# A change to a kernel

A Trainium2 kernel in Tile for eight cores. Each change is traced through the code before it is run; then its result is given, and at the end why.

## The inputs

From the reference program:

~~~python
kernel_name = 'mk_xattn_seq_d1_seqx_r4_59430a'
~~~

The reference program's inputs, by name, type and shape, before any split over the cores:

~~~text
x: bfloat16 [32, 128, 512]
ctx_2048: bfloat16 [32, 128, 512]
mask_1x1xSxS2_fc1: bfloat16 [1, 1, 128, 128]
mask_Bx1xSxS2_ff1: bfloat16 [32, 1, 128, 128]
L0_xattn_ln1_s: bfloat16 [512]
L0_xattn_ln1_b: bfloat16 [512]
L0_xattn_w_qkv: bfloat16 [512, 1536]
L0_xattn_b_qkv: bfloat16 [1536]
L0_xattn_w_ao: bfloat16 [512, 512]
L0_xattn_b_ao: bfloat16 [512]
L0_xattn_ln2_s: bfloat16 [512]
L0_xattn_ln2_b: bfloat16 [512]
L0_xattn_w_q: bfloat16 [512, 512]
L0_xattn_b_q: bfloat16 [512]
L0_xattn_w_kv: bfloat16 [512, 1024]
L0_xattn_b_kv: bfloat16 [1024]
L0_xattn_w_co: bfloat16 [512, 512]
L0_xattn_b_co: bfloat16 [512]
L0_xattn_ln3_s: bfloat16 [512]
L0_xattn_ln3_b: bfloat16 [512]
L0_xattn_w1: bfloat16 [512, 2048]
L0_xattn_b1: bfloat16 [2048]
L0_xattn_w2: bfloat16 [2048, 512]
L0_xattn_b2: bfloat16 [512]
~~~

## The kernel

This version passes the check below.

~~~python
import concourse.bass as bass
import concourse.tile as tile
from concourse import mybir
from concourse.masks import make_identity
from concourse.replica_groups import get_dma_mask_from_physical, logical_to_physical_core_id
F32 = mybir.dt.float32
BF = mybir.dt.bfloat16
A = mybir.AluOpType
AF = mybir.ActivationFunctionType
P = 128
H = 512
NH = 16
HD = 32
NB = 4
C4 = 4
EPS = 1e-5
SHIFT = 10000.0
INV = 1.0 / (HD ** 0.5)
_SH = ("core_a", "core_b", "hbm")
def input_shard_spec():
    return {
        "x": (_SH, None, None),
        "ctx_2048": (_SH, None, None),
        "mask_Bx1xSxS2_ff1": (_SH, None, None, None),
    }
ROWS = [[("L0_xattn_ln1_s", 4), ("L0_xattn_ln1_b", 4), ("L0_xattn_b_qkv", 12)],
        [("L0_xattn_ln2_s", 4), ("L0_xattn_ln2_b", 4), ("L0_xattn_ln3_s", 4), ("L0_xattn_ln3_b", 4), ("L0_xattn_b_q", 4),
         ("L0_xattn_b_kv", 8), ("L0_xattn_b1", 16)]]
class _Buf:
    def __init__(self, tag, bufs, make):
        self.tag, self.bufs, self.make = tag, bufs, make
        self.users, self.tile, self.given = [], None, False
class _Op:
    __slots__ = ("eng", "cost", "fn", "deps", "allocs", "prio", "start", "end", "left", "succ", "lat")
class _Plan:
    def __init__(self):
        self.ops, self.last_w, self.readers = [], {}, {}
        self.prio = 0
    def add(self, eng, cost, fn, rd=(), wr=(), after=(), lat=0.0):
        op = _Op()
        op.eng, op.cost, op.fn, op.prio, op.start, op.lat = eng, cost, fn, (self.prio, len(self.ops)), None, lat
        deps, op.allocs = set(after), []
        for k in (*rd, *wr):
            b = k[0] if isinstance(k, tuple) and isinstance(k[0], _Buf) else k
            if isinstance(b, _Buf):
                if b not in op.allocs:
                    op.allocs.append(b)
                    b.users.append(op)
        for k in rd:
            deps.update(self.last_w.get(k, ()))
            self.readers.setdefault(k, []).append(op)
        for k in wr:
            deps.update(self.last_w.get(k, ()))
            deps.update(self.readers.pop(k, ()))
            self.last_w[k] = [op]
        deps.discard(op)
        op.deps = deps
        self.ops.append(op)
        return op
    def emit(self):
        free, given, order = {}, {}, []
        dma_free = 0.0
        for op in self.ops:
            op.succ = []
        for op in self.ops:
            op.left = len(op.deps)
            for d in op.deps:
                d.succ.append(op)
        ready = [op for op in self.ops if not op.left]
        while ready:
            best = {}
            for op in ready:
                t = free.get(op.eng, 0.0)
                blocked = False
                for d in op.deps:
                    t = max(t, d.end if d.eng == op.eng else d.end + 0.2)
                for b in op.allocs:
                    if b.given:
                        continue
                    if b.tag == "mm" and any(d.start is None for u in b.users for d in u.deps if d not in b.users):
                        blocked = True
                        break
                    g = given.get(b.tag, [])
                    if len(g) >= b.bufs:
                        for u in g[-b.bufs].users:
                            if u.start is None:
                                blocked = True
                                break
                            t = max(t, u.end + (0.0 if u.eng == op.eng else 0.2))
                    if blocked:
                        break
                if blocked:
                    continue
                best.setdefault(op.eng, []).append((t, op))
            if not best:
                def nm(o): return f"{o.prio[0]}.{o.eng}.{o.cost:.2f}"
                L=[]
                for op in ready:
                    for b in op.allocs:
                        g=given.get(b.tag,[])
                        if not b.given and len(g)>=b.bufs:
                            L.append(nm(op)+" wants "+b.tag+" held until "+str([nm(u)+"("+",".join(nm(d) for d in u.deps if d.start is None)+")" for u in g[-b.bufs].users if u.start is None]))
                raise AssertionError("\n".join(L))
            assert best
            pick = None
            for eng, cand in best.items():
                t0 = max(min(t for t, _ in cand), free.get(eng, 0.0))
                t, op = min(((t, op) for t, op in cand if t <= t0 + 0.03), key=lambda c: c[1].prio)
                if pick is None or t < pick[0]:
                    pick = (t, op)
            t, op = pick
            op.start = t
            free[op.eng] = t + op.cost
            op.end = t + op.cost
            if op.lat:
                dma_free = max(dma_free, t + 1.0) + op.lat
                op.end = dma_free + 0.9
            for b in op.allocs:
                if not b.given:
                    b.given = True
                    given.setdefault(b.tag, []).append(b)
            order.append(op)
            ready.remove(op)
            for n in op.succ:
                n.left -= 1
                if not n.left:
                    ready.append(n)
        assert len(order) == len(self.ops)
        order.sort(key=lambda o: o.start)
        import collections
        bz=collections.Counter()
        for o in order: bz[o.eng]+=o.cost
        print("PLAN end", max(o.end for o in order), dict(bz))
        st=collections.OrderedDict()
        for o in order: st.setdefault(o.prio[0],[]).append(o)
        for p in sorted(st): print(p, "%.1f-%.1f"%(st[p][0].start,max(o.end for o in st[p])), end="; ")
        print()
        for op in order:
            for b in op.allocs:
                b.tile = b.tile or b.make()
            op.fn()
def kernel(tc, ins, outs):
    nc = tc.nc
    x_d, e_d = ins["x"], ins["ctx_2048"]
    W = {k[len("L0_xattn_"):]: v for k, v in ins.items() if k.startswith("L0_xattn_")}
    out_d = outs[0]
    import contextlib
    with contextlib.ExitStack() as es:
        const = es.enter_context(tc.tile_pool(name="const", bufs=1))
        work = es.enter_context(tc.tile_pool(name="work", bufs=2))
        psS = es.enter_context(tc.tile_pool(name="psS", bufs=1, space=bass.MemoryType.PSUM))
        psM = es.enter_context(tc.tile_pool(name="psM", bufs=4, space=bass.MemoryType.PSUM))
        plan = _Plan()
        add = plan.add
        COL = 0.55e-3
        def buf(tag, shape, dtype, bufs):
            return _Buf(tag, bufs, lambda: work.tile(shape, dtype, name=tag, bufs=bufs))
        def mm(shape=(P, H), dtype=F32):
            return _Buf("mm", 4, lambda: psM.tile(list(shape), dtype, name="mm"))
        ident = const.tile([P, P], BF, name="ident")
        mhalf = const.tile([P, 1], F32, name="mhalf")
        hund = const.tile([P, H], BF, name="hund")
        sv1 = [const.tile([P, NH, HD + 1], BF, name=f"sv{b}") for b in range(NB)]
        cv1 = [const.tile([P, NH, HD + 1], BF, name=f"cv{b}") for b in range(NB)]
        add("Pool", 0.6, lambda: make_identity(nc, ident[:]), wr=["ident"])
        add("Pool", 0.1, lambda: nc.gpsimd.memset(mhalf[:], -0.5), wr=["mhalf"])
        add("DVE", 0.6, lambda: nc.vector.memset(hund[:], 100.0), wr=["hund"])
        def ones():
            for t in (*sv1, *cv1):
                nc.vector.memset(t[:, :, HD:HD + 1], 1.0)
        add("DVE", 0.2, ones, wr=["ones"])
        def warm():
            wps = psS.tile([P, H], F32, name="S0")
            for i in range(9):
                nc.tensor.matmul(wps[:], lhsT=hund[:, 0:P], rhs=hund[:], start=True, stop=True)
        add("PE", 4.0, warm, rd=["hund"])
        xt = const.tile([P, NB, H], BF, name="xt")
        enc = const.tile([P, NB, H], BF, name="enc")
        encT = const.tile([P, C4, NB, P], BF, name="encT")
        off = {}
        vrows = []
        for k, rows in enumerate(ROWS):
            n_rows = sum(n for _, n in rows)
            vrows.append((const.tile([n_rows, P], BF, name=f"vrow{k}"), const.tile([P, n_rows], F32, name=f"vcol{k}"), n_rows))
            r = 0
            for name, n in rows:
                off[name[len("L0_xattn_"):]] = (k, r)
                r += n
        def col(name, i, n=1):
            k, o = off[name]
            return vrows[k][1][:, o + i:o + i + n]
        def row_load(k, name, n, q):
            r = off[name[len("L0_xattn_"):]][1]
            q.dma_start(out=vrows[k][0][r:r + n, :], in_=ins[name].rearrange("(n p) -> n p", p=P))
        def load(mb, fn, key, eng="SP", cost=0.4, after=()):
            add(eng, cost, fn, wr=[key], lat=mb * 3.15, after=after)
        late = []
        def x_load(b):
            load(0.125, lambda: nc.sync.dma_start(out=xt[:, b, :], in_=x_d[b]), ("x", b))
        x_load(0)
        for name, n in ROWS[0]:
            load(0.01, lambda name=name, n=n: row_load(0, name, n, nc.scalar), name, "ACT")
        w_t = {}
        def w_load(key, name, lo, c0, c1, kc, n):
            t = w_t.get(key)
            if t is None:
                t = w_t[key] = const.tile([P, kc, n], BF, name="w_" + key)
            src = W[name].rearrange("(c p) n -> p c n", p=P)
            return t, src
        def w_piece(key, name, lo=0, after=()):
            t, src = w_load(key, name, lo, 0, C4, C4, H)
            load(0.5, lambda: nc.sync.dma_start(out=t[:], in_=src[:, :, lo:lo + H]), key, after=after)
        def w1_piece(i, after=()):
            t, src = w_load("w1", "w1", 0, 0, C4, C4, 4 * H)
            load(0.5, lambda: nc.sync.dma_start(out=t[:, :, i * H:(i + 1) * H], in_=src[:, :, i * H:(i + 1) * H]), ("w1", i), after=after)
        def w2_piece(i, after=()):
            t, src = w_load("w2", "w2", 0, 0, C4, 16, H)
            load(0.5, lambda: nc.sync.dma_start(out=t[:, 4 * i:4 * i + 4, :], in_=src[:, 4 * i:4 * i + 4, :]), ("w2", i), after=after)
        load(0.5, lambda: nc.sync.dma_start(out=enc[:], in_=e_d[:].rearrange("b p f -> p b f")), "enc")
        w_piece("ck", "w_kv", 0)
        w_piece("sq", "w_qkv", 0)
        w_piece("sk", "w_qkv", H)
        x_load(1)
        w_piece("sv", "w_qkv", 2 * H)
        x_load(2)
        x_load(3)
        w_piece("cv", "w_kv", H)
        w_piece("ao", "w_ao")
        mself = const.tile([P, P], BF, name="mself")
        mcross = const.tile([P, NB, P], BF, name="mcross")
        bcast = {}
        def bcast_load(name):
            t = bcast[name] = const.tile([P, H], BF, name=name + "_bc")
            load(0.12, lambda: nc.gpsimd.dma_start(out=t[:], in_=W[name][:].unsqueeze(0).to_broadcast([P, H])), name + "_bc", "Pool", 0.6)
        bq = {n: const.tile([P, 4], F32, name=n + "_s") for n in ("b_qkv", "b_q")}
        def vec_table(k, bname):
            vrow, vcol, n_rows = vrows[k]
            t = mm((P, n_rows), BF)
            add("PE", 0.1, lambda: nc.tensor.transpose(t.tile[:], vrow[:], ident[0:n_rows, 0:n_rows]),
                rd=["ident"] + [name for name, _ in ROWS[k]], wr=[t])
            def fin():
                nc.vector.tensor_copy(vcol[:], t.tile[:])
                nc.vector.tensor_single_scalar(out=bq[bname][:], in_=col(bname, 0, 4), scalar=INV, op=A.mult)
            add("DVE", 0.3, fin, rd=[t], wr=[f"vcol{k}"])
        def layernorm_T(src, src_key, names, vk, dst, dst_key):
            mv, st, rs = buf("mv", [P, 2], F32, 4), buf("st", [P, 6], F32, 4), buf("rs", [P, 1], F32, 4)
            xn = buf("xn", [P, H], BF, 2)
            def stats():
                nc.vector.bn_stats(st.tile[:], src())
                nc.vector.bn_aggr(mv.tile[:], st.tile[:])
            add("DVE", 0.75, stats, rd=[src_key], wr=[st, mv])
            def rstd():
                nc.gpsimd.tensor_scalar(out=rs.tile[:], in0=mv.tile[:, 1:2], scalar1=EPS, scalar2=1.0, op0=A.add, op1=A.mult)
                nc.gpsimd.tensor_tensor(out=rs.tile[:], in0=rs.tile[:], in1=mhalf[:], op=A.pow)
            add("Pool", 0.75, rstd, rd=[mv, "mhalf"], wr=[rs])
            add("DVE", 0.33, lambda: nc.vector.tensor_scalar(out=xn.tile[:], in0=src(), scalar1=mv.tile[:, 0:1], scalar2=rs.tile[:],
                                                             op0=A.subtract, op1=A.mult), rd=[src_key, mv, rs], wr=[xn])
            pt = mm((P, C4, P), BF)
            def tr():
                for c in range(C4):
                    nc.tensor.transpose(pt.tile[:, c, :], xn.tile[:, c * P:(c + 1) * P], ident[:])
            add("PE", 4 * P * COL, tr, rd=[xn, "ident"], wr=[pt])
            def g_dve():
                for c in (0, 2):
                    nc.vector.tensor_scalar(out=dst(c), in0=pt.tile[:, c, :], scalar1=col(names[0], c), scalar2=col(names[1], c),
                                            op0=A.mult, op1=A.add)
            def g_act():
                for c in (1, 3):
                    nc.scalar.activation(out=dst(c), in_=pt.tile[:, c, :], func=AF.Identity, bias=col(names[1], c), scale=col(names[0], c))
            add("DVE", 0.4, g_dve, rd=[pt, vk], wr=[dst_key + (0,)])
            add("ACT", 0.55, g_act, rd=[pt, vk], wr=[dst_key + (1,)])
        def proj_T(out, w, w_key, lhs, lhs_keys, evac):
            ps = mm((P, C4, P))
            def mms():
                for j in range(4):
                    for c in range(C4):
                        nc.tensor.matmul(ps.tile[:, j, :], lhsT=w_t[w][:, c, j * P:(j + 1) * P], rhs=lhs(c), start=(c == 0), stop=(c == C4 - 1))
            add("PE", 16 * P * COL, mms, rd=[w, *lhs_keys], wr=[ps])
            if evac[0] == "q":
                def ev():
                    nc.vector.scalar_tensor_tensor(out=out.tile[:], in0=ps.tile[:], scalar=INV,
                                                   in1=bq[evac[1]][:].unsqueeze(2).to_broadcast([P, C4, P]), op0=A.mult, op1=A.add)
                add("DVE", 0.65, ev, rd=[ps, evac[2]], wr=[out])
            else:
                def ev():
                    for j in range(4):
                        nc.scalar.activation(out=out.tile[:, j, :], in_=ps.tile[:, j, :], func=AF.Identity, bias=col(evac[1], 4 + j), scale=1.0)
                add("ACT", 1.0, ev, rd=[ps, evac[2]], wr=[out])
        def proj_V(dst, dst_key, w, lhs, lhs_keys, eng):
            ps = mm()
            def mms():
                for c in range(C4):
                    nc.tensor.matmul(ps.tile[:], lhsT=lhs(c), rhs=w_t[w][:, c, :], start=(c == 0), stop=(c == C4 - 1))
            add("PE", 4 * H * COL, mms, rd=[w, *lhs_keys], wr=[ps])
            def ev():
                src = ps.tile[:].rearrange("p (h d) -> p h d", d=HD)
                if eng == "ACT":
                    nc.scalar.copy(dst[:, :, 0:HD], src)
                else:
                    nc.vector.tensor_copy(dst[:, :, 0:HD], src)
            add(eng, 0.55, ev, rd=[ps, "ones"], wr=[dst_key])
        def fold_bias(dst, dst_key, bname, lo, w, b, vk):
            bvb = buf("bvb", [P, C4, P], BF, 1)
            add("DVE", 0.35, lambda: nc.vector.tensor_copy(bvb.tile[:], col(bname, lo, C4).unsqueeze(2).to_broadcast([P, C4, P])),
                rd=[vk], wr=[bvb])
            ps = mm()
            def mms():
                for c in range(C4):
                    nc.tensor.matmul(ps.tile[:], lhsT=bvb.tile[:, c, :], rhs=w_t[w][:, c, :], start=(c == 0), stop=(c == C4 - 1))
            add("PE", 4 * H * COL, mms, rd=[bvb, w], wr=[ps])
            add("DVE", 0.6, lambda: nc.vector.tensor_tensor(out=dst[:], in0=ps.tile[:], in1=bcast[b][:], op=A.add), rd=[ps, b + "_bc"], wr=[dst_key])
        def attention(qT, q_key, kT, k_key, v1, v_key, mask, mask_key, w, dst, resid, exp_after=()):
            exps = []
            S = [_Buf(f"S{g}", 1, lambda g=g: psS.tile([P, 4, P], F32, name=f"S{g}")) for g in range(4)]
            def scores():
                for g in range(4):
                    nc.tensor.matmul(S[g].tile[:].rearrange("p c k -> p (c k)"), lhsT=hund[32 * g:32 * g + 1, 0:P], rhs=hund[32 * g:32 * g + 1, :],
                                     start=True, stop=False, tile_position=(32 * g, 0), skip_group_check=True)
                for c in range(4):
                    for g in range(4):
                        nc.tensor.matmul(S[g].tile[:, c, :], lhsT=qT(g, c), rhs=kT(g, c), start=False, stop=(c == 3),
                                         tile_position=(32 * g, 0), skip_group_check=True)
            add("PE", 0.8, scores, rd=["hund", q_key, k_key], wr=S)
            nm, mx = buf("nm", [P, 16], F32, 2), buf("mx", [P, 16], F32, 2)
            Pt, PT = buf("Pt", [P, 4, 4, P], BF, 2), buf("PT", [P, 4, 4, P], BF, 2)
            for g in range(4):
                T = buf("T", [P, 4, P], F32, 4)
                def masked(g=g, T=T):
                    for c in range(4):
                        hh = 4 * g + c
                        nc.vector.tensor_tensor_reduce(out=T.tile[:, c, :], in0=S[g].tile[:, c, :], in1=mask, op0=A.mult, op1=A.max,
                                                       scale=1.0, scalar=-3e38, accum_out=mx.tile[:, hh:hh + 1])
                    if g % 2 == 1:
                        nc.vector.tensor_single_scalar(out=nm.tile[:, 4 * g:4 * g + 4], in_=mx.tile[:, 4 * g:4 * g + 4], scalar=-1.0, op=A.mult)
                add("DVE", 0.85 + 0.08 * (g % 2), masked, rd=[S[g], mask_key], wr=[T, (mx, g), (nm, g)])
                if g % 2 == 0:
                    add("Pool", 1.0, lambda g=g, T=T: nc.gpsimd.tensor_tensor(
                        out=T.tile[:], in0=T.tile[:], in1=mx.tile[:, 4 * g:4 * g + 4].unsqueeze(2).to_broadcast([P, 4, P]), op=A.subtract),
                        rd=[(mx, g)], wr=[T])
                    e = add("ACT", 0.53, lambda g=g, T=T: nc.scalar.activation(out=Pt.tile[:, g], in_=T.tile[:], func=AF.Exp, scale=1.0),
                            rd=[T], wr=[(Pt, g)], after=exp_after)
                else:
                    def ex(g=g, T=T):
                        for c in range(4):
                            hh = 4 * g + c
                            nc.scalar.activation(out=Pt.tile[:, g, c, :], in_=T.tile[:, c, :], func=AF.Exp, bias=nm.tile[:, hh:hh + 1], scale=1.0)
                    e = add("ACT", 1.18, ex, rd=[T, (nm, g)], wr=[(Pt, g)], after=exp_after)
                exps.append(e)
                if g % 2 == 1:
                    tr = add("SP", 1.15, lambda g=g: nc.sync.dma_start_transpose(PT.tile[:, g - 1:g + 1].rearrange("p g c q -> p (g c) q"),
                                                                           Pt.tile[:, g - 1:g + 1].rearrange("p g c q -> p (g c q)")),
                        rd=[(Pt, g - 1), (Pt, g)], wr=[(PT, g // 2)], lat=0.9)
                    if late:
                        late.pop(0)([tr])
            ctx = buf("ctx", [P, H], BF, 2)
            for gp in range(2):
                o, rec = mm((P, 8, HD + 1)), buf("rec", [P, 8], F32, 4)
                def pv(gp=gp, o=o):
                    for i in range(8):
                        g, c = 2 * gp + i // 4, i % 4
                        nc.tensor.matmul(o.tile[:, i, :], lhsT=PT.tile[:, g, c, :], rhs=v1[:, 4 * c + g, :], start=True, stop=True)
                add("PE", 0.4, pv, rd=[(PT, gp), v_key], wr=[o])
                def norm(gp=gp, o=o, rec=rec):
                    ctx_v = ctx.tile[:].rearrange("p (c g d) -> p g c d", c=4, g=4)
                    nc.vector.reciprocal(rec.tile[:], o.tile[:, :, HD])
                    nc.vector.tensor_tensor(out=ctx_v[:, 2 * gp:2 * gp + 2], in0=o.tile[:, :, 0:HD].rearrange("p (g c) d -> p g c d", g=2),
                                            in1=rec.tile[:].rearrange("p (g c) -> p g c", g=2).unsqueeze(3).to_broadcast([P, 2, 4, HD]), op=A.mult)
                add("DVE", 0.5, norm, rd=[o], wr=[(ctx, gp), rec])
            pt, ctxT = mm((P, C4, P), BF), buf("ctxT", [P, C4, P], BF, 2)
            def tr():
                for c in range(C4):
                    nc.tensor.transpose(pt.tile[:, c, :], ctx.tile[:, c * P:(c + 1) * P], ident[:])
            add("PE", 4 * P * COL, tr, rd=[(ctx, 0), (ctx, 1), "ident"], wr=[pt])
            add("ACT", 0.5, lambda: nc.scalar.copy(ctxT.tile[:], pt.tile[:]), rd=[pt], wr=[ctxT])
            ps = mm()
            def mms():
                for c in range(C4):
                    nc.tensor.matmul(ps.tile[:], lhsT=ctxT.tile[:, c, :], rhs=w_t[w][:, c, :], start=(c == 0), stop=(c == C4 - 1))
            add("PE", 4 * H * COL, mms, rd=[ctxT, w], wr=[ps])
            add("DVE", 0.62, lambda: nc.vector.tensor_tensor(out=dst.tile[:], in0=ps.tile[:], in1=resid.tile[:], op=A.add), rd=[ps, resid], wr=[dst])
            return exps
        ckT = const.tile([P, C4, NB, P], BF, name="ckT")
        mine = const.tile([P, NB, H], BF, name="mine")
        bias_ao = const.tile([P, H], F32, name="bias_ao")
        bias_co = const.tile([P, H], F32, name="bias_co")
        qT, kT, xb, x1, q2, x2, lnT3, xb3 = ({} for _ in range(8))
        def enc_T(b):
            pt = mm((P, C4, P), BF)
            def tr():
                for c in range(C4):
                    nc.tensor.transpose(pt.tile[:, c, :], enc[:, b, c * P:(c + 1) * P], ident[:])
            add("PE", 0.45, tr, rd=["enc", "ident"], wr=[pt])
            if b % 2:
                add("ACT", 0.5, lambda: nc.scalar.copy(encT[:, :, b, :], pt.tile[:]), rd=[pt], wr=[("encT", b)])
            else:
                add("DVE", 0.4, lambda: nc.vector.tensor_copy(encT[:, :, b, :], pt.tile[:]), rd=[pt], wr=[("encT", b)])
        def enc_k(j):
            ps = mm()
            def mms():
                for c in range(C4):
                    nc.tensor.matmul(ps.tile[:], lhsT=w_t["ck"][:, c, j * P:(j + 1) * P], rhs=encT[:, c].rearrange("p b t -> p (b t)"),
                                     start=(c == 0), stop=(c == C4 - 1))
            add("PE", 4 * H * COL, mms, rd=["ck"] + [("encT", b) for b in range(NB)], wr=[ps])
            add("ACT", 0.58, lambda: nc.scalar.activation(out=ckT[:, j].rearrange("p b t -> p (b t)"), in_=ps.tile[:], func=AF.Identity,
                                                          bias=col("b_kv", j), scale=1.0), rd=[ps, "vcol1"], wr=[("ckT", j)])
        def enc_v(b):
            proj_V(cv1[b], ("cv1", b), "cv", lambda c: encT[:, c, b, :], [("encT", b)], "DVE")
        def a(b):
            lnT = buf("lnT", [P, C4, P], BF, 3)
            layernorm_T(lambda: xt[:, b, :], ("x", b), ("ln1_s", "ln1_b"), "vcol0", lambda c: lnT.tile[:, c, :], (lnT,))
            keys = [(lnT, 0), (lnT, 1)]
            qT[b], kT[b] = buf("qT", [P, C4, P], BF, 3), buf("kT", [P, C4, P], BF, 3)
            proj_T(qT[b], "sq", None, lambda c: lnT.tile[:, c, :], keys, ("q", "b_qkv", "vcol0"))
            proj_T(kT[b], "sk", None, lambda c: lnT.tile[:, c, :], keys, ("k", "b_qkv", "vcol0"))
            proj_V(sv1[b], ("sv1", b), "sv", lambda c: lnT.tile[:, c, :], keys, "ACT")
        def b_(b):
            xb[b] = buf("xb", [P, H], F32, 4)
            x1[b] = buf("x1", [P, H], F32, 5)
            add("Pool", 1.1, lambda: nc.gpsimd.tensor_tensor(out=xb[b].tile[:], in0=xt[:, b, :], in1=bias_ao[:], op=A.add),
                rd=[("x", b), "bias_ao"], wr=[xb[b]])
            sl = lambda t, g, c: t.tile[32 * g:32 * g + 32, c, :]
            return attention(lambda g, c: sl(qT[b], g, c), qT[b], lambda g, c: sl(kT[b], g, c), kT[b], sv1[b], ("sv1", b),
                             mself[:], "mself", "ao", x1[b], xb[b])
        def cpre(b):
            lnT = buf("lnT", [P, C4, P], BF, 3)
            layernorm_T(lambda: x1[b].tile[:], x1[b], ("ln2_s", "ln2_b"), "vcol1", lambda c: lnT.tile[:, c, :], (lnT,))
            q2[b] = buf("qT", [P, C4, P], BF, 3)
            proj_T(q2[b], "q", None, lambda c: lnT.tile[:, c, :], [(lnT, 0), (lnT, 1)], ("q", "b_q", "vcol1"))
        def c_(b, exp_after=()):
            r = buf("xb", [P, H], F32, 4)
            x2[b] = buf("x1", [P, H], F32, 5)
            add("Pool", 1.1, lambda: nc.gpsimd.tensor_tensor(out=r.tile[:], in0=x1[b].tile[:], in1=bias_co[:], op=A.add),
                rd=[x1[b], "bias_co"], wr=[r])
            k_keys = [("ckT", j) for j in range(4)]
            e = attention(lambda g, c: q2[b].tile[32 * g:32 * g + 32, c, :], q2[b], lambda g, c: ckT[32 * g:32 * g + 32, c, b, :], k_keys[-1],
                          cv1[b], ("cv1", b), mcross[:, b, :], "mcross", "co", x2[b], r, exp_after)
            return e
        def dpre(b):
            hf, i = b // 2, b % 2
            if i == 0:
                lnT3[hf] = buf("lnT3", [P, C4, 2, P], BF, 2)
            layernorm_T(lambda: x2[b].tile[:], x2[b], ("ln3_s", "ln3_b"), "vcol1", lambda c: lnT3[hf].tile[:, c, i, :], (lnT3[hf], i))
            xb3[b] = buf("xb", [P, H], F32, 4)
            add("Pool", 1.1, lambda: nc.gpsimd.tensor_tensor(out=xb3[b].tile[:], in0=x2[b].tile[:], in1=bcast["b2"][:], op=A.add),
                rd=[x2[b], "b2_bc"], wr=[xb3[b]])
        hT = {}
        def mlp1(hf, gelu_after):
            hT[hf] = buf("hT", [P, 16, 2, P], BF, 1)
            gelus = []
            for jj in range(8):
                ps = mm((P, 2, 2 * P))
                def mms(ps=ps, jj=jj):
                    for k in range(2):
                        j = 2 * jj + k
                        for c in range(C4):
                            nc.tensor.matmul(ps.tile[:, k, :], lhsT=w_t["w1"][:, c, j * P:(j + 1) * P],
                                             rhs=lnT3[hf].tile[:, c].rearrange("p b t -> p (b t)"), start=(c == 0), stop=(c == C4 - 1))
                add("PE", 4 * H * COL, mms, rd=[("w1", jj // 2)] + [(lnT3[hf], i, k) for i in range(2) for k in range(2)], wr=[ps])
                def gl(ps=ps, jj=jj):
                    for k in range(2):
                        j = 2 * jj + k
                        nc.scalar.activation(out=hT[hf].tile[:, j].rearrange("p b t -> p (b t)"), in_=ps.tile[:, k, :], func=AF.Gelu_apprx_tanh,
                                             bias=col("b1", j), scale=1.0)
                gelus.append(add("ACT", 0.75, gl, rd=[ps, "vcol1"], wr=[(hT[hf], jj)], after=gelu_after))
            return gelus
        def mlp2(b):
            hf, i = b // 2, b % 2
            ps = mm()
            for q in range(4):
                def mms(q=q):
                    for c in range(4 * q, 4 * q + 4):
                        nc.tensor.matmul(ps.tile[:], lhsT=hT[hf].tile[:, c, i, :], rhs=w_t["w2"][:, c, :], start=(c == 0), stop=(c == 15))
                add("PE", 4 * H * COL, mms, rd=[("w2", q), (hT[hf], 2 * q), (hT[hf], 2 * q + 1)], wr=[ps])
            add("DVE", 0.62, lambda: nc.vector.tensor_tensor(out=mine[:, b, :], in0=ps.tile[:], in1=xb3[b].tile[:], op=A.add),
                rd=[ps, xb3[b]], wr=[("mine", b)])
        def stage(p, f, *args):
            plan.prio = p
            return f(*args)
        stage(0, vec_table, 0, "b_qkv")
        stage(1, a, 0)
        load(0.05, lambda: nc.gpsimd.dma_start(out=mself[:], in_=ins["mask_1x1xSxS2_fc1"][0, 0]), "mself", "Pool", 0.6)
        for name, n in ROWS[1]:
            load(0.01, lambda name=name, n=n: row_load(1, name, n, nc.gpsimd), name, "Pool", 0.55)
        bcast_load("b_ao")
        for b in range(NB):
            stage(2, enc_T, b)
        stage(2, vec_table, 1, "b_q")
        w_load("q", "w_q", 0, 0, C4, C4, H)
        w_load("co", "w_co", 0, 0, C4, C4, H)
        w_load("w1", "w1", 0, 0, C4, C4, 4 * H)
        w_load("w2", "w2", 0, 0, C4, 16, H)
        late.append(lambda t: w_piece("q", "w_q", 0, t))
        late.append(lambda t: w_piece("co", "w_co", 0, t))
        for i in range(4):
            late.append(lambda t, i=i: w1_piece(i, t))
        for i in range(4):
            late.append(lambda t, i=i: w2_piece(i, t))
        load(0.12, lambda: nc.gpsimd.dma_start(out=mcross[:], in_=ins["mask_Bx1xSxS2_ff1"].rearrange("b o q k -> q (b o) k")), "mcross", "Pool", 0.8)
        bcast_load("b_co")
        bcast_load("b2")
        stage(5, fold_bias, bias_ao, "bias_ao", "b_qkv", 8, "ao", "b_ao", "vcol0")
        stage(4, b_, 0)
        stage(6, a, 1)
        for j in range(4):
            stage(11, enc_k, j)
        stage(7, b_, 1)
        stage(8, a, 2)
        stage(9, b_, 2)
        stage(12, enc_v, 0)
        stage(12, fold_bias, bias_co, "bias_co", "b_kv", 4, "co", "b_co", "vcol1")
        stage(13, cpre, 0)
        ex = stage(14, c_, 0)
        stage(15, enc_v, 1)
        stage(15, cpre, 1)
        ex += stage(16, c_, 1)
        stage(17, a, 3)
        ex += stage(18, b_, 3)
        stage(19, enc_v, 2)
        stage(19, cpre, 2)
        ex += stage(20, c_, 2)
        stage(21, dpre, 0)
        stage(22, dpre, 1)
        stage(23, enc_v, 3)
        stage(23, cpre, 3)
        gel = stage(24, mlp1, 0, ex)
        ex = stage(25, c_, 3, gel)
        stage(26, mlp2, 0)
        stage(26, mlp2, 1)
        stage(27, dpre, 2)
        stage(27, dpre, 3)
        stage(28, mlp1, 1, ex)
        stage(29, mlp2, 2)
        stage(29, mlp2, 3)
        with tc.manual_schedule():
            plan.emit()
        every = const.tile([P, 7, NB * H], BF, name="every")
        with tc.collective(replica_groups=[list(range(8))], shared_outs=[every[:]], sems=4) as cc:
            for arm in tc.SwitchCoreId([mybir.EngineType.Pool, mybir.EngineType.SP], n=128):
                me = arm.logical % 8
                root_phys = logical_to_physical_core_id(arm.logical - me)
                masks = {}
                for r in range(1, 8):
                    masks[r] = get_dma_mask_from_physical(logical_to_physical_core_id(arm.logical - me + r), root_phys)
                if me == 0:
                    cc.wait_entry_barrier(synchronizes=[every[:]])
                    for b in range(NB):
                        cc.wait_inc(cc.sems[b], sum(bin(m).count("1") for m in masks.values()), acquire=[every[:, :, b * H:(b + 1) * H]])
                    for b in range(NB):
                        nc.sync.dma_start(out=out_d[b], in_=mine[:, b, :])
                        nc.sync.dma_start(out=out_d[4 + b:32:4].rearrange("r p f -> p r f"), in_=every[:, :, b * H:(b + 1) * H])
                else:
                    for b in range(NB):
                        cc.remote_dma(every[:, me - 1, b * H:(b + 1) * H], mine[:, b, :], remote_sem=cc.sems[b],
                                      pid=root_phys % 8, routing_id=arm.pa.rid, dma_engine_mask=masks[me])
~~~

## The check

Each version is built for the chip and then run in the instruction-level simulator with its race detector on. The run must end, and the outputs must be finite and agree with the reference within bounds. A version can fail by a data race, a semaphore race, a deadlock, NaN or inf, wrong values, a read of memory that it has not written, or a refusal by the build. The simulator fills memory that was never written with NaN and refuses most reads of bytes that still belong to an earlier tile. Tile gives a tile its slot at its first write; tiles of one tag take their slots in the order in which the code first writes them, while other ready work may be reordered; a deadlock over slots is found when the kernel is built.

## Change 1, to the kernel above

~~~diff
--- before.py
+++ after.py
@@ -16,6 +16,8 @@
 EPS = 1e-5
 SHIFT = 10000.0
 INV = 1.0 / (HD ** 0.5)
+SEQ = [("b", 0), ("b", 1), ("b", 2), ("c", 0), ("b", 3), ("c", 1), ("d", (0,)), ("c", 2), ("d", (1,)), ("c", 3), ("d", (2,)), ("d", (3,))]
+DMA_T = set()
 _SH = ("core_a", "core_b", "hbm")
 def input_shard_spec():
     return {
@@ -57,7 +59,24 @@
         op.deps = deps
         self.ops.append(op)
         return op
+    def rank(self):
+        waiting = {op: 0 for op in self.ops}
+        for op in self.ops:
+            for d in op.deps:
+                waiting[d] += 1
+        level = {op: 0.0 for op in self.ops}
+        todo = [op for op in self.ops if not waiting[op]]
+        while todo:
+            op = todo.pop()
+            level[op] += op.cost + (op.lat + 1.9 if op.lat else 0.0)
+            op.prio = (-level[op], op.prio[1])
+            for d in op.deps:
+                level[d] = max(level[d], level[op] + (0.2 if d.eng != op.eng else 0.0))
+                waiting[d] -= 1
+                if not waiting[d]:
+                    todo.append(d)
     def emit(self):
+        self.rank()
         free, given, order = {}, {}, []
         dma_free = 0.0
         for op in self.ops:
@@ -92,16 +111,7 @@
                 if blocked:
                     continue
                 best.setdefault(op.eng, []).append((t, op))
-            if not best:
-                def nm(o): return f"{o.prio[0]}.{o.eng}.{o.cost:.2f}"
-                L=[]
-                for op in ready:
-                    for b in op.allocs:
-                        g=given.get(b.tag,[])
-                        if not b.given and len(g)>=b.bufs:
-                            L.append(nm(op)+" wants "+b.tag+" held until "+str([nm(u)+"("+",".join(nm(d) for d in u.deps if d.start is None)+")" for u in g[-b.bufs].users if u.start is None]))
-                raise AssertionError("\n".join(L))
-            assert best
+            assert best, "no operation can run"
             pick = None
             for eng, cand in best.items():
                 t0 = max(min(t for t, _ in cand), free.get(eng, 0.0))
@@ -127,14 +137,6 @@
                     ready.append(n)
         assert len(order) == len(self.ops)
         order.sort(key=lambda o: o.start)
-        import collections
-        bz=collections.Counter()
-        for o in order: bz[o.eng]+=o.cost
-        print("PLAN end", max(o.end for o in order), dict(bz))
-        st=collections.OrderedDict()
-        for o in order: st.setdefault(o.prio[0],[]).append(o)
-        for p in sorted(st): print(p, "%.1f-%.1f"%(st[p][0].start,max(o.end for o in st[p])), end="; ")
-        print()
         for op in order:
             for b in op.allocs:
                 b.tile = b.tile or b.make()
@@ -242,7 +244,7 @@
                 nc.vector.tensor_copy(vcol[:], t.tile[:])
                 nc.vector.tensor_single_scalar(out=bq[bname][:], in_=col(bname, 0, 4), scalar=INV, op=A.mult)
             add("DVE", 0.3, fin, rd=[t], wr=[f"vcol{k}"])
-        def layernorm_T(src, src_key, names, vk, dst, dst_key):
+        def layernorm_T(src, src_key, names, vk, dst, dst_key, dma):
             mv, st, rs = buf("mv", [P, 2], F32, 4), buf("st", [P, 6], F32, 4), buf("rs", [P, 1], F32, 4)
             xn = buf("xn", [P, H], BF, 2)
             def stats():
@@ -255,11 +257,15 @@
             add("Pool", 0.75, rstd, rd=[mv, "mhalf"], wr=[rs])
             add("DVE", 0.33, lambda: nc.vector.tensor_scalar(out=xn.tile[:], in0=src(), scalar1=mv.tile[:, 0:1], scalar2=rs.tile[:],
                                                              op0=A.subtract, op1=A.mult), rd=[src_key, mv, rs], wr=[xn])
-            pt = mm((P, C4, P), BF)
-            def tr():
-                for c in range(C4):
-                    nc.tensor.transpose(pt.tile[:, c, :], xn.tile[:, c * P:(c + 1) * P], ident[:])
-            add("PE", 4 * P * COL, tr, rd=[xn, "ident"], wr=[pt])
+            if dma:
+                pt = buf("lnraw", [P, C4, P], BF, 2)
+                add("SP", 1.15, lambda: nc.sync.dma_start_transpose(pt.tile[:], xn.tile[:]), rd=[xn], wr=[pt], lat=0.45)
+            else:
+                pt = mm((P, C4, P), BF)
+                def tr():
+                    for c in range(C4):
+                        nc.tensor.transpose(pt.tile[:, c, :], xn.tile[:, c * P:(c + 1) * P], ident[:])
+                add("PE", 4 * P * COL, tr, rd=[xn, "ident"], wr=[pt])
             def g_dve():
                 for c in (0, 2):
                     nc.vector.tensor_scalar(out=dst(c), in0=pt.tile[:, c, :], scalar1=col(names[0], c), scalar2=col(names[1], c),
@@ -309,8 +315,9 @@
                     nc.tensor.matmul(ps.tile[:], lhsT=bvb.tile[:, c, :], rhs=w_t[w][:, c, :], start=(c == 0), stop=(c == C4 - 1))
             add("PE", 4 * H * COL, mms, rd=[bvb, w], wr=[ps])
             add("DVE", 0.6, lambda: nc.vector.tensor_tensor(out=dst[:], in0=ps.tile[:], in1=bcast[b][:], op=A.add), rd=[ps, b + "_bc"], wr=[dst_key])
-        def attention(qT, q_key, kT, k_key, v1, v_key, mask, mask_key, w, dst, resid, exp_after=()):
-            exps = []
+        table = {"exp": [], "gelu": [], "scores": []}
+        def attention(qT, q_key, kT, k_keys, v1, v_key, mask, mask_key, w, dst, resid, dma):
+            exp_after = table["gelu"]
             S = [_Buf(f"S{g}", 1, lambda g=g: psS.tile([P, 4, P], F32, name=f"S{g}")) for g in range(4)]
             def scores():
                 for g in range(4):
@@ -320,7 +327,7 @@
                     for g in range(4):
                         nc.tensor.matmul(S[g].tile[:, c, :], lhsT=qT(g, c), rhs=kT(g, c), start=False, stop=(c == 3),
                                          tile_position=(32 * g, 0), skip_group_check=True)
-            add("PE", 0.8, scores, rd=["hund", q_key, k_key], wr=S)
+            table["scores"] = [add("PE", 0.8, scores, rd=["hund", q_key, *k_keys], wr=S, after=table["scores"])]
             nm, mx = buf("nm", [P, 16], F32, 2), buf("mx", [P, 16], F32, 2)
             Pt, PT = buf("Pt", [P, 4, 4, P], BF, 2), buf("PT", [P, 4, 4, P], BF, 2)
             for g in range(4):
@@ -345,7 +352,7 @@
                             hh = 4 * g + c
                             nc.scalar.activation(out=Pt.tile[:, g, c, :], in_=T.tile[:, c, :], func=AF.Exp, bias=nm.tile[:, hh:hh + 1], scale=1.0)
                     e = add("ACT", 1.18, ex, rd=[T, (nm, g)], wr=[(Pt, g)], after=exp_after)
-                exps.append(e)
+                table["exp"].append(e)
                 if g % 2 == 1:
                     tr = add("SP", 1.15, lambda g=g: nc.sync.dma_start_transpose(PT.tile[:, g - 1:g + 1].rearrange("p g c q -> p (g c) q"),
                                                                            Pt.tile[:, g - 1:g + 1].rearrange("p g c q -> p (g c q)")),
@@ -366,19 +373,22 @@
                     nc.vector.tensor_tensor(out=ctx_v[:, 2 * gp:2 * gp + 2], in0=o.tile[:, :, 0:HD].rearrange("p (g c) d -> p g c d", g=2),
                                             in1=rec.tile[:].rearrange("p (g c) -> p g c", g=2).unsqueeze(3).to_broadcast([P, 2, 4, HD]), op=A.mult)
                 add("DVE", 0.5, norm, rd=[o], wr=[(ctx, gp), rec])
-            pt, ctxT = mm((P, C4, P), BF), buf("ctxT", [P, C4, P], BF, 2)
-            def tr():
-                for c in range(C4):
-                    nc.tensor.transpose(pt.tile[:, c, :], ctx.tile[:, c * P:(c + 1) * P], ident[:])
-            add("PE", 4 * P * COL, tr, rd=[(ctx, 0), (ctx, 1), "ident"], wr=[pt])
-            add("ACT", 0.5, lambda: nc.scalar.copy(ctxT.tile[:], pt.tile[:]), rd=[pt], wr=[ctxT])
+            ctxT = buf("ctxT", [P, C4, P], BF, 2)
+            if dma:
+                add("SP", 1.15, lambda: nc.sync.dma_start_transpose(ctxT.tile[:], ctx.tile[:]), rd=[(ctx, 0), (ctx, 1)], wr=[ctxT], lat=0.45)
+            else:
+                pt = mm((P, C4, P), BF)
+                def tr():
+                    for c in range(C4):
+                        nc.tensor.transpose(pt.tile[:, c, :], ctx.tile[:, c * P:(c + 1) * P], ident[:])
+                add("PE", 4 * P * COL, tr, rd=[(ctx, 0), (ctx, 1), "ident"], wr=[pt])
+                add("ACT", 0.5, lambda: nc.scalar.copy(ctxT.tile[:], pt.tile[:]), rd=[pt], wr=[ctxT])
             ps = mm()
             def mms():
                 for c in range(C4):
                     nc.tensor.matmul(ps.tile[:], lhsT=ctxT.tile[:, c, :], rhs=w_t[w][:, c, :], start=(c == 0), stop=(c == C4 - 1))
             add("PE", 4 * H * COL, mms, rd=[ctxT, w], wr=[ps])
             add("DVE", 0.62, lambda: nc.vector.tensor_tensor(out=dst.tile[:], in0=ps.tile[:], in1=resid.tile[:], op=A.add), rd=[ps, resid], wr=[dst])
-            return exps
         ckT = const.tile([P, C4, NB, P], BF, name="ckT")
         mine = const.tile([P, NB, H], BF, name="mine")
         bias_ao = const.tile([P, H], F32, name="bias_ao")
@@ -407,7 +417,7 @@
             proj_V(cv1[b], ("cv1", b), "cv", lambda c: encT[:, c, b, :], [("encT", b)], "DVE")
         def a(b):
             lnT = buf("lnT", [P, C4, P], BF, 3)
-            layernorm_T(lambda: xt[:, b, :], ("x", b), ("ln1_s", "ln1_b"), "vcol0", lambda c: lnT.tile[:, c, :], (lnT,))
+            layernorm_T(lambda: xt[:, b, :], ("x", b), ("ln1_s", "ln1_b"), "vcol0", lambda c: lnT.tile[:, c, :], (lnT,), ("a", b) in DMA_T)
             keys = [(lnT, 0), (lnT, 1)]
             qT[b], kT[b] = buf("qT", [P, C4, P], BF, 3), buf("kT", [P, C4, P], BF, 3)
             proj_T(qT[b], "sq", None, lambda c: lnT.tile[:, c, :], keys, ("q", "b_qkv", "vcol0"))
@@ -419,60 +429,62 @@
             add("Pool", 1.1, lambda: nc.gpsimd.tensor_tensor(out=xb[b].tile[:], in0=xt[:, b, :], in1=bias_ao[:], op=A.add),
                 rd=[("x", b), "bias_ao"], wr=[xb[b]])
             sl = lambda t, g, c: t.tile[32 * g:32 * g + 32, c, :]
-            return attention(lambda g, c: sl(qT[b], g, c), qT[b], lambda g, c: sl(kT[b], g, c), kT[b], sv1[b], ("sv1", b),
-                             mself[:], "mself", "ao", x1[b], xb[b])
+            attention(lambda g, c: sl(qT[b], g, c), qT[b], lambda g, c: sl(kT[b], g, c), [kT[b]], sv1[b], ("sv1", b),
+                             mself[:], "mself", "ao", x1[b], xb[b], ("b", b) in DMA_T)
         def cpre(b):
             lnT = buf("lnT", [P, C4, P], BF, 3)
-            layernorm_T(lambda: x1[b].tile[:], x1[b], ("ln2_s", "ln2_b"), "vcol1", lambda c: lnT.tile[:, c, :], (lnT,))
+            layernorm_T(lambda: x1[b].tile[:], x1[b], ("ln2_s", "ln2_b"), "vcol1", lambda c: lnT.tile[:, c, :], (lnT,), ("q", b) in DMA_T)
             q2[b] = buf("qT", [P, C4, P], BF, 3)
             proj_T(q2[b], "q", None, lambda c: lnT.tile[:, c, :], [(lnT, 0), (lnT, 1)], ("q", "b_q", "vcol1"))
-        def c_(b, exp_after=()):
+        def c_(b):
             r = buf("xb", [P, H], F32, 4)
             x2[b] = buf("x1", [P, H], F32, 5)
             add("Pool", 1.1, lambda: nc.gpsimd.tensor_tensor(out=r.tile[:], in0=x1[b].tile[:], in1=bias_co[:], op=A.add),
                 rd=[x1[b], "bias_co"], wr=[r])
             k_keys = [("ckT", j) for j in range(4)]
-            e = attention(lambda g, c: q2[b].tile[32 * g:32 * g + 32, c, :], q2[b], lambda g, c: ckT[32 * g:32 * g + 32, c, b, :], k_keys[-1],
-                          cv1[b], ("cv1", b), mcross[:, b, :], "mcross", "co", x2[b], r, exp_after)
-            return e
-        def dpre(b):
-            hf, i = b // 2, b % 2
-            if i == 0:
-                lnT3[hf] = buf("lnT3", [P, C4, 2, P], BF, 2)
-            layernorm_T(lambda: x2[b].tile[:], x2[b], ("ln3_s", "ln3_b"), "vcol1", lambda c: lnT3[hf].tile[:, c, i, :], (lnT3[hf], i))
-            xb3[b] = buf("xb", [P, H], F32, 4)
-            add("Pool", 1.1, lambda: nc.gpsimd.tensor_tensor(out=xb3[b].tile[:], in0=x2[b].tile[:], in1=bcast["b2"][:], op=A.add),
-                rd=[x2[b], "b2_bc"], wr=[xb3[b]])
+            attention(lambda g, c: q2[b].tile[32 * g:32 * g + 32, c, :], q2[b], lambda g, c: ckT[32 * g:32 * g + 32, c, b, :], k_keys,
+                          cv1[b], ("cv1", b), mcross[:, b, :], "mcross", "co", x2[b], r, ("c", b) in DMA_T)
+        def dpre(g):
+            n = len(g)
+            lnT3[g] = buf(f"lnT3_{n}", [P, C4, n, P], BF, 2)
+            for i, b in enumerate(g):
+                layernorm_T(lambda b=b: x2[b].tile[:], x2[b], ("ln3_s", "ln3_b"), "vcol1", lambda c, i=i: lnT3[g].tile[:, c, i, :], (lnT3[g], i), ("d", b) in DMA_T)
+                xb3[b] = buf("xb", [P, H], F32, 4)
+                add("Pool", 1.1, lambda b=b: nc.gpsimd.tensor_tensor(out=xb3[b].tile[:], in0=x2[b].tile[:], in1=bcast["b2"][:], op=A.add),
+                    rd=[x2[b], "b2_bc"], wr=[xb3[b]])
         hT = {}
-        def mlp1(hf, gelu_after):
-            hT[hf] = buf("hT", [P, 16, 2, P], BF, 1)
+        def mlp1(g):
+            n = len(g)
+            per = 4 // n
+            hT[g] = buf(f"hT_{n}", [P, 16, n * P], BF, 1 if n == 2 else 2)
             gelus = []
-            for jj in range(8):
-                ps = mm((P, 2, 2 * P))
+            for jj in range(16 // per):
+                ps = mm((P, per, n * P))
                 def mms(ps=ps, jj=jj):
-                    for k in range(2):
-                        j = 2 * jj + k
+                    for k in range(per):
+                        j = per * jj + k
                         for c in range(C4):
                             nc.tensor.matmul(ps.tile[:, k, :], lhsT=w_t["w1"][:, c, j * P:(j + 1) * P],
-                                             rhs=lnT3[hf].tile[:, c].rearrange("p b t -> p (b t)"), start=(c == 0), stop=(c == C4 - 1))
-                add("PE", 4 * H * COL, mms, rd=[("w1", jj // 2)] + [(lnT3[hf], i, k) for i in range(2) for k in range(2)], wr=[ps])
+                                             rhs=lnT3[g].tile[:, c].rearrange("p b t -> p (b t)"), start=(c == 0), stop=(c == C4 - 1))
+                add("PE", 4 * H * COL, mms, rd=[("w1", per * jj // 4)] + [(lnT3[g], i, k) for i in range(n) for k in range(2)], wr=[ps])
                 def gl(ps=ps, jj=jj):
-                    for k in range(2):
-                        j = 2 * jj + k
-                        nc.scalar.activation(out=hT[hf].tile[:, j].rearrange("p b t -> p (b t)"), in_=ps.tile[:, k, :], func=AF.Gelu_apprx_tanh,
-                                             bias=col("b1", j), scale=1.0)
-                gelus.append(add("ACT", 0.75, gl, rd=[ps, "vcol1"], wr=[(hT[hf], jj)], after=gelu_after))
-            return gelus
-        def mlp2(b):
-            hf, i = b // 2, b % 2
-            ps = mm()
-            for q in range(4):
-                def mms(q=q):
-                    for c in range(4 * q, 4 * q + 4):
-                        nc.tensor.matmul(ps.tile[:], lhsT=hT[hf].tile[:, c, i, :], rhs=w_t["w2"][:, c, :], start=(c == 0), stop=(c == 15))
-                add("PE", 4 * H * COL, mms, rd=[("w2", q), (hT[hf], 2 * q), (hT[hf], 2 * q + 1)], wr=[ps])
-            add("DVE", 0.62, lambda: nc.vector.tensor_tensor(out=mine[:, b, :], in0=ps.tile[:], in1=xb3[b].tile[:], op=A.add),
-                rd=[ps, xb3[b]], wr=[("mine", b)])
+                    for k in range(per):
+                        j = per * jj + k
+                        nc.scalar.activation(out=hT[g].tile[:, j, :], in_=ps.tile[:, k, :], func=AF.Gelu_apprx_tanh, bias=col("b1", j), scale=1.0)
+                gelus.append(add("ACT", per * (0.15 + 0.1 * n) + (1.3 if jj == 0 else 0), gl, rd=[ps, "vcol1"],
+                                 wr=[(hT[g], per * jj + k) for k in range(per)], after=table["exp"]))
+            table["gelu"] = table["gelu"] + gelus if not table["exp"] else gelus
+            table["exp"] = []
+        def mlp2(g):
+            for i, b in enumerate(g):
+                ps = mm()
+                for q in range(4):
+                    def mms(q=q, ps=ps, i=i):
+                        for c in range(4 * q, 4 * q + 4):
+                            nc.tensor.matmul(ps.tile[:], lhsT=hT[g].tile[:, c, i * P:(i + 1) * P], rhs=w_t["w2"][:, c, :], start=(c == 0), stop=(c == 15))
+                    add("PE", 4 * H * COL, mms, rd=[("w2", q)] + [(hT[g], 4 * q + k) for k in range(4)], wr=[ps])
+                add("DVE", 0.62, lambda b=b, ps=ps: nc.vector.tensor_tensor(out=mine[:, b, :], in0=ps.tile[:], in1=xb3[b].tile[:], op=A.add),
+                    rd=[ps, xb3[b]], wr=[("mine", b)])
         def stage(p, f, *args):
             plan.prio = p
             return f(*args)
@@ -498,39 +510,26 @@
         load(0.12, lambda: nc.gpsimd.dma_start(out=mcross[:], in_=ins["mask_Bx1xSxS2_ff1"].rearrange("b o q k -> q (b o) k")), "mcross", "Pool", 0.8)
         bcast_load("b_co")
         bcast_load("b2")
-        stage(5, fold_bias, bias_ao, "bias_ao", "b_qkv", 8, "ao", "b_ao", "vcol0")
-        stage(4, b_, 0)
-        stage(6, a, 1)
-        for j in range(4):
-            stage(11, enc_k, j)
-        stage(7, b_, 1)
-        stage(8, a, 2)
-        stage(9, b_, 2)
-        stage(12, enc_v, 0)
-        stage(12, fold_bias, bias_co, "bias_co", "b_kv", 4, "co", "b_co", "vcol1")
-        stage(13, cpre, 0)
-        ex = stage(14, c_, 0)
-        stage(15, enc_v, 1)
-        stage(15, cpre, 1)
-        ex += stage(16, c_, 1)
-        stage(17, a, 3)
-        ex += stage(18, b_, 3)
-        stage(19, enc_v, 2)
-        stage(19, cpre, 2)
-        ex += stage(20, c_, 2)
-        stage(21, dpre, 0)
-        stage(22, dpre, 1)
-        stage(23, enc_v, 3)
-        stage(23, cpre, 3)
-        gel = stage(24, mlp1, 0, ex)
-        ex = stage(25, c_, 3, gel)
-        stage(26, mlp2, 0)
-        stage(26, mlp2, 1)
-        stage(27, dpre, 2)
-        stage(27, dpre, 3)
-        stage(28, mlp1, 1, ex)
-        stage(29, mlp2, 2)
-        stage(29, mlp2, 3)
+        fold_bias(bias_ao, "bias_ao", "b_qkv", 8, "ao", "b_ao", "vcol0")
+        crossed = False
+        for name, arg in SEQ:
+            if name == "b":
+                if arg:
+                    a(arg)
+                b_(arg)
+            elif name == "c":
+                if not crossed:
+                    crossed = True
+                    for j in range(4):
+                        enc_k(j)
+                    fold_bias(bias_co, "bias_co", "b_kv", 4, "co", "b_co", "vcol1")
+                enc_v(arg)
+                cpre(arg)
+                c_(arg)
+            else:
+                dpre(arg)
+                mlp1(arg)
+                mlp2(arg)
         with tc.manual_schedule():
             plan.emit()
         every = const.tile([P, 7, NB * H], BF, name="every")
~~~

### Trace

1. The hunks in order.
 - New constants `SEQ` (12 entries) and `DMA_T = set()`.
 - `rank()` replaces stage numbers by critical-path priorities, called at the head of `emit`.
 - The diagnostics become `assert best, "no operation can run"`; the prints go.
 - `layernorm_T` and `attention` gain a `dma` branch (tags `lnraw`, `ctxT`).
 - A dict `table` carries exps, gelus and the last scores; scores are chained; `k_keys` is a list.
 - `dpre`, `mlp1`, `mlp2` take tuples; tags become `lnT3_1`, `hT_1`; the PSUM shape is (P, per, n*P).
 - The tail runs `SEQ` instead of the stage list.

2. `rank`. `waiting[d]` counts the successors of d; an op pops only when all its successors have popped, so `level` is final when `op.prio = (-level[op], op.prio[1])` is set. `prio[1]` is the creation index, read once. The smallest prio has the longest tail. `deps` are untouched, so only the order of operations that no chain of `deps` joins can change.

3. Dead branches. `("a", b) in DMA_T` and its siblings are always False. `lnraw` is never made and no new transposing DMA appears. Every `layernorm_T` call passes the seventh argument, and both `attention` calls pass `dma`.

4. Keys before readers, in program order. Does `fold_bias(bias_co, ...)` find a writer of "co"? `late` holds 10 loads and each attention pops two: b0 gives q, co; b1 gives w1 pieces 0, 1; b2 gives 2, 3; c0 gives w2 pieces 0, 1; b3 gives 2, 3. The co fold runs at c0, after b0. `enc_k` precedes the first `c_`. d(0) comes after b3, so all of w1 and w2 have writers. `a(0)` stays in its stage call, and a(1..3) run under `if arg:`. Nothing is read unwritten here.

5. `k_keys`. The old code read only ("ckT", 3); now `*k_keys` names all four, which adds edges only.

6. MLP shapes with n=1. `per` = 4, 4 trips, `ps` is (128, 4, 128) fp32 = 2 KiB, one bank. Trip 0 covers j 0..3, trip 2 covers 8..11, trip 3 covers 12..15; `("w1", per * jj // 4)` gives jj, the 512-column piece containing those j. Four groups share a bank, each finished (c = 0..3) before the next `start`. The Trainium skill says on its PSUM page that `first_mm` clears bits and leaves data, so finished groups survive.
 hT keys written: 4jj+k. mlp2 reads `(hT[g], 4 * q + k)`, matching its c range 4q..4q+3. lnT3 keys: `dst_key + (0,)` yields (lnT3[g], i, 0), and mlp1 reads (lnT3[g], i, k). Late-bound variables are pinned by `ps=ps`, `i=i`, `b=b`.

7. Space. hT was one slot of 8192 bytes; `hT_1` is two of 4096. lnT3 was two of 2048; `lnT3_1` is two of 1024. PSUM stays at four S banks plus four mm banks.

8. Table dependences. c2 takes d0's gelus; d1's gelus follow c2's exps; c3 follows d1's gelus; d2's gelus follow c3's exps; then `table["exp"] = []`, so d3's gelus carry no `after`. d3 needs x2[3], which needs c3's exps through data. Lists given to `after` are copied into a set, so later appends create no cycle.

9. Warm-up. `warm` has no successor, so its level is just 4.0. Could it land between a scores op and its reads and take S0, a slot the plan does not count for it? PE ready times: `hund` finishes by about 0.8 on DVE (only `ones` can precede it), so warm can start near 1.0. The first rival, `vec_table`, waits for DMA rows whose end is at least 1.0 + latency + 0.9. The pick takes the smallest start within 0.03, so warm goes first despite its rank.

10. Slot cycles, `qT` (3). Scores run b0 b1 b2 c0 b3 c1 c2 c3 by `after=table["scores"]`. With order q0 q1 q2 q3 cp0: q3 waits for scores b0, cp0 for b1, cp1 for b2, cp2 for b3. If cp0..cp2 precede q3, q3 waits for c0, which is scheduled before b3. No scores op needs an mm slot itself, and pv needs one while waiting projections hold at most about three: cp2 cannot exist until b2 has finished.

11. Slot cycles, `xb` (4) and `x1` (5). All four xb[b] become ready together at bias_ao and come first. r0..r3 then follow their release; xb3_0 waits on xb[3] or r0, xb3_3 on r3 or xb3_0. Each is freed by an earlier member of the scores chain. The sixth x1 tile waits on x1[0], whose readers are r0 and cpre(0).

12. Slot cycles, `hT_1` (2). Could mlp1(2) fill all four mm slots while waiting for d0's hT, with mlp2(0) needing one? mlp2 has a short tail, so it ranks below. But mlp1(2)'s mm allocation is blocked until its gelus' deps have started: c3's exps, after d1's gelus, after c2's exps, after d0's gelus. mlp2(0) is ready from d0's gelus on and takes the gaps on PE; once its first piece has the slot the rest need no new one. No cycle is shown, though this one rests on timing. `lnT3_1`: d2 waits on mlp1(0), already forced before c2's exps.

13. Plan order against emission order. An mm op may be unblocked late and carry an early start, but mm tiles are all first written on PE, whose starts never decrease. The op that takes a slot starts after that slot's earlier users end, so sorting by start emits those users before it. Could the emission break a data dependence? `t = max(t, d.end ...)` with positive costs keeps producers earlier, and Tile derives the semaphores from emitted accesses.

14. Collective part: unchanged; `mine[:, b, :]` is still written for b 0..3 by `mlp2(g)` with its default-bound `b`.

15. Weighing. No data fault or illegal operand was found. The riskiest new element is the greedy plan with four mm slots and two `hT_1` slots under critical-path ranks; the mm rule `any(d.start is None ...)` together with the exp/gelu chain closes the cycles traced. Residual risk is "no operation can run" or a slot deadlock. The forecast is a pass.

Verdict before the run: it passes the check (chance of passing: 77 in 100).

### Result

The version passed the check.

## Why change 1 passed

A near version read memory that it had not written, or went out of bounds:

~~~text
concourse.bass_interp.WorkerFailure: Worker process crashed during simulation: 1 (exit code 1), 2 (exit code 1), 3 (exit code 1), 4 (exit code 1), 5 (exit code 1), 6 (exit code 1), 7 (exit code 1), 8 (exit code 1)
Worker 1 raised RuntimeError: Attempt to read data for sbuf tensor ckT_134 (id: 34) accessed memory that's uninitialized
(The other workers' errors are in this exception's `raised`, and on stderr.)
~~~

From that version to this one (the hunks that bear on the fault; 5 others are left out):

~~~diff
--- before.py
+++ after.py
@@ -312,5 +317,5 @@
             add("DVE", 0.6, lambda: nc.vector.tensor_tensor(out=dst[:], in0=ps.tile[:], in1=bcast[b][:], op=A.add), rd=[ps, b + "_bc"], wr=[dst_key])
         table = {"exp": [], "gelu": [], "scores": []}
-        def attention(qT, q_key, kT, k_key, v1, v_key, mask, mask_key, w, dst, resid):
+        def attention(qT, q_key, kT, k_keys, v1, v_key, mask, mask_key, w, dst, resid, dma):
             exp_after = table["gelu"]
             S = [_Buf(f"S{g}", 1, lambda g=g: psS.tile([P, 4, P], F32, name=f"S{g}")) for g in range(4)]
@@ -323,5 +328,5 @@
                         nc.tensor.matmul(S[g].tile[:, c, :], lhsT=qT(g, c), rhs=kT(g, c), start=False, stop=(c == 3),
                                          tile_position=(32 * g, 0), skip_group_check=True)
-            table["scores"] = [add("PE", 0.8, scores, rd=["hund", q_key, k_key], wr=S, after=table["scores"])]
+            table["scores"] = [add("PE", 0.8, scores, rd=["hund", q_key, *k_keys], wr=S, after=table["scores"])]
             nm, mx = buf("nm", [P, 16], F32, 2), buf("mx", [P, 16], F32, 2)
             Pt, PT = buf("Pt", [P, 4, 4, P], BF, 2), buf("PT", [P, 4, 4, P], BF, 2)
@@ -421,9 +430,9 @@
                 rd=[("x", b), "bias_ao"], wr=[xb[b]])
             sl = lambda t, g, c: t.tile[32 * g:32 * g + 32, c, :]
-            attention(lambda g, c: sl(qT[b], g, c), qT[b], lambda g, c: sl(kT[b], g, c), kT[b], sv1[b], ("sv1", b),
-                             mself[:], "mself", "ao", x1[b], xb[b])
+            attention(lambda g, c: sl(qT[b], g, c), qT[b], lambda g, c: sl(kT[b], g, c), [kT[b]], sv1[b], ("sv1", b),
+                             mself[:], "mself", "ao", x1[b], xb[b], ("b", b) in DMA_T)
         def cpre(b):
             lnT = buf("lnT", [P, C4, P], BF, 3)
-            layernorm_T(lambda: x1[b].tile[:], x1[b], ("ln2_s", "ln2_b"), "vcol1", lambda c: lnT.tile[:, c, :], (lnT,))
+            layernorm_T(lambda: x1[b].tile[:], x1[b], ("ln2_s", "ln2_b"), "vcol1", lambda c: lnT.tile[:, c, :], (lnT,), ("q", b) in DMA_T)
             q2[b] = buf("qT", [P, C4, P], BF, 3)
             proj_T(q2[b], "q", None, lambda c: lnT.tile[:, c, :], [(lnT, 0), (lnT, 1)], ("q", "b_q", "vcol1"))
@@ -434,11 +443,11 @@
                 rd=[x1[b], "bias_co"], wr=[r])
             k_keys = [("ckT", j) for j in range(4)]
-            attention(lambda g, c: q2[b].tile[32 * g:32 * g + 32, c, :], q2[b], lambda g, c: ckT[32 * g:32 * g + 32, c, b, :], k_keys[-1],
-                          cv1[b], ("cv1", b), mcross[:, b, :], "mcross", "co", x2[b], r)
+            attention(lambda g, c: q2[b].tile[32 * g:32 * g + 32, c, :], q2[b], lambda g, c: ckT[32 * g:32 * g + 32, c, b, :], k_keys,
+                          cv1[b], ("cv1", b), mcross[:, b, :], "mcross", "co", x2[b], r, ("c", b) in DMA_T)
         def dpre(g):
             n = len(g)
             lnT3[g] = buf(f"lnT3_{n}", [P, C4, n, P], BF, 2)
             for i, b in enumerate(g):
-                layernorm_T(lambda b=b: x2[b].tile[:], x2[b], ("ln3_s", "ln3_b"), "vcol1", lambda c, i=i: lnT3[g].tile[:, c, i, :], (lnT3[g], i))
+                layernorm_T(lambda b=b: x2[b].tile[:], x2[b], ("ln3_s", "ln3_b"), "vcol1", lambda c, i=i: lnT3[g].tile[:, c, i, :], (lnT3[g], i), ("d", b) in DMA_T)
                 xb3[b] = buf("xb", [P, H], F32, 4)
                 add("Pool", 1.1, lambda b=b: nc.gpsimd.tensor_tensor(out=xb3[b].tile[:], in0=x2[b].tile[:], in1=bcast["b2"][:], op=A.add),
~~~

The riskiest point is the cross-attention scores' read of `ckT[32 * g:32 * g + 32, c, b, :]` for c 0..3, because all four column blocks must be written first. Each block has its own key, written by `enc_k(j)`. The planner adds an edge only where the keys or `after` name one, and Tile takes its dependences from the order in which the plan emits.

`c_` now passes `k_keys`, and the scores declare `rd=["hund", q_key, *k_keys]`, so all four writes precede the read.

The near version passed `k_keys[-1]`, which named only block 3. `rank()` is not among the differing lines, so it was there too. Without readers, the ACT operations of blocks 0 to 2 have level 0.58 and their PE operations about 1.91 (1.13 + 0.2 + 0.58), near the bottom of the order. Scores could therefore be emitted before those writes. The message names `ckT_134` as uninitialized; it does not say which block, but block 3 had its edge, so the unwritten block is one of 0 to 2.

The kernel before the change also named only the last key. There `stage(11, enc_k, j)` gave all four one stage with rising creation indices, so block 3 came last and the scores, in stage 14, waited for it: blocks 0 to 2 were protected by priority, not by an edge of their own.

The deciding rule comes from the code; the message confirms it.

On a chip. No chip run of this version is shown, and a pass in the simulator leaves that open.

The trace in hindsight. The forecast was right. Step 5 decided it: "now `*k_keys` names all four". It did not join this to step 2, where `rank` removes the stage order that had covered the missing three keys, so the new edges are necessary and not merely harmless; step 15 placed the main risk in slots instead. By the code one sentence of step 11 is too wide: "Each is freed by an earlier member of the scores chain" does not hold for `xb3_0`, whose only reader is the closing addition of `mlp2`. The pass settles the slot doubts of steps 10 to 12 for this plan. Step 10's "at most about three" and step 12's "this one rests on timing" were estimates, not counts.

To carry over. When a planner's fixed stage order is replaced by critical-path ranks, check that every read names the key of each block it touches, because a write whose key nobody reads can rank near the end of the order and be emitted after the read.
